# A change to a kernel

A Trainium2 kernel in Tile for eight cores. Each change is traced through the code before it is run; then its result is given, and at the end why.

## The inputs

From the reference program:

~~~python
kernel_name = 'mk_decoder_preln_d1_seqx_r4_1216a4'
~~~

The reference program's inputs, by name, type and shape, before any split over the cores:

~~~text
x: bfloat16 [4, 1024, 256]
ctx_1024: bfloat16 [4, 77, 256]
L0_attn_Wq: bfloat16 [256, 256]
L0_attn_bq: bfloat16 [256]
L0_attn_Wk: bfloat16 [256, 256]
L0_attn_bk: bfloat16 [256]
L0_attn_Wv: bfloat16 [256, 256]
L0_attn_bv: bfloat16 [256]
L0_attn_Wo: bfloat16 [256, 256]
L0_attn_bo: bfloat16 [256]
L0_attn_orf: bfloat16 [64, 16]
L0_xattn_Wq: bfloat16 [256, 256]
L0_xattn_bq: bfloat16 [256]
L0_xattn_Wk: bfloat16 [256, 256]
L0_xattn_bk: bfloat16 [256]
L0_xattn_Wv: bfloat16 [256, 256]
L0_xattn_bv: bfloat16 [256]
L0_xattn_Wo: bfloat16 [256, 256]
L0_xattn_bo: bfloat16 [256]
L0_ffn_gate_w: bfloat16 [16, 256]
L0_ffn_w_gate_up: bfloat16 [16, 256, 256]
L0_ffn_w_down: bfloat16 [16, 128, 256]
L0_ffn_shared_w_gate: bfloat16 [704, 256]
L0_ffn_shared_w_up: bfloat16 [704, 256]
L0_ffn_shared_w_down: bfloat16 [256, 704]
L0_ffn_shared_gate_w: bfloat16 [1, 256]
~~~

## The kernel

This version passes the check below.

~~~python
from contextlib import ExitStack
import concourse.bass as bass
import concourse.tile as tile
from concourse import mybir
from concourse.libnrt import ArmIdentity
from concourse.kernels.custom_comms.operand import get_peer_info
BF = mybir.dt.bfloat16
F32 = mybir.dt.float32
U32 = mybir.dt.uint32
ALU = mybir.AluOpType
ACTF = mybir.ActivationFunctionType
AX = mybir.AxisListType
POOL = mybir.EngineType.Pool
SP = mybir.EngineType.SP
NT = 4
GROUPS = [list(range(8))]
def input_shard_spec():
    return {
        "x": (("core_a", "core_b"), "hbm", None),
        "ctx_1024": (("core_a", "core_b"), None, None),
    }
def kernel(tc, ins, outs):
    nc = tc.nc
    comm = ExitStack()
    consts = tc.sbuf_pool(name="consts", bufs=1)
    work = tc.sbuf_pool(name="work", bufs=2)
    psum = tc.psum_pool(name="psum", bufs=2)
    dram = tc.tile_pool(name="dram", bufs=1, space=bass.MemoryType.DRAM)
    with consts as cp, work as wp, psum as pp, dram as dp, tc.manual_schedule():
        _body(tc, nc, ins, outs[0], comm, cp, wp, pp, dp)
def _body(tc, nc, ins, out, comm, cp, wp, pp, dp):
    def const(shape, dt, name):
        return cp.tile(shape, dt, name=name)
    def mmps(name="mm"):
        return pp.tile([128, 512], F32, name=name, tag="mm", bufs=4)
    def trps(name="tr"):
        return pp.tile([128, 1024], BF, name=name, tag="mm", bufs=4)
    def axps(name="ax"):
        return pp.tile([128, 512], F32, name=name, tag="aux", bufs=2)
    def axtr(name="axt"):
        return pp.tile([128, 1024], BF, name=name, tag="aux", bufs=2)
    resb = [pp.tile([128, 2, 256], F32, name=f"res{k}", tag=f"res{k}", bufs=1) for k in range(2)]
    def res(t):
        return resb[t % 2][:, t // 2, :]
    def mm(o, lhsT, rhs, start, stop=True):
        nc.tensor.matmul(o, lhsT=lhsT, rhs=rhs, start=start, stop=stop, skip_group_check=True)
    x_sb = const([128, NT, 256], BF, "x_sb")
    xin = ins["x"].rearrange("b n d -> (b n) d").rearrange("(t p) d -> p t d", p=128)
    def load_w(name, eng):
        t = const([128, 2, 256], BF, "w_" + name)
        eng.dma_start(t[:], ins[name].rearrange("(c p) i -> p c i", p=128))
        return t
    def load_col(name, eng):
        t = const([128, 2], BF, "c_" + name)
        eng.dma_start(t[:], ins[name].rearrange("(c p) -> p c", p=128))
        return t
    def load_row_b(name, eng):
        t = const([128, 256], BF, "r_" + name)
        eng.dma_start(t[:], ins[name].rearrange("(o n) -> o n", o=1).broadcast_to([128, 256]))
        return t
    nc.sync.dma_start(x_sb[:, 0:2, :], xin[:, 0:2, :])
    nc.scalar.dma_start(x_sb[:, 2:4, :], xin[:, 2:4, :])
    orf_n = const([64, 16], BF, "orf_n")
    nc.scalar.dma_start(orf_n[:], ins["L0_attn_orf"][:, :])
    nc.scalar.preload_act_table_set("natural_log_exp_and_others")
    wk_n = load_w("L0_attn_Wk", nc.sync)
    wv_n = load_w("L0_attn_Wv", nc.sync)
    bk_c = load_col("L0_attn_bk", nc.scalar)
    wq_n = load_w("L0_attn_Wq", nc.sync)
    bq_c = load_col("L0_attn_bq", nc.sync)
    bv_b = load_row_b("L0_attn_bv", nc.sync)
    wo_n = load_w("L0_attn_Wo", nc.sync)
    xwk = load_w("L0_xattn_Wk", nc.sync)
    ctx = const([77, 256], BF, "ctx")
    nc.sync.dma_start(ctx[:], ins["ctx_1024"].rearrange("b n d -> (b n) d"))
    xbk_c = load_col("L0_xattn_bk", nc.sync)
    xbv_c = load_col("L0_xattn_bv", nc.sync)
    xwv = load_w("L0_xattn_Wv", nc.sync)
    xwo = load_w("L0_xattn_Wo", nc.sync)
    xwq = load_w("L0_xattn_Wq", nc.sync)
    bo_b = load_row_b("L0_attn_bo", nc.sync)
    xbq_c = load_col("L0_xattn_bq", nc.sync)
    xbo_b = load_row_b("L0_xattn_bo", nc.sync)
    gw_n = const([17, 256], BF, "gw_n")
    nc.sync.dma_start(gw_n[0:16, :], ins["L0_ffn_gate_w"][:, :])
    nc.sync.dma_start(gw_n[16:17, :], ins["L0_ffn_shared_gate_w"][:, :])
    def load_sh(name):
        t = const([128, 6, 256], BF, "s_" + name)
        src = ins[name]
        nc.sync.dma_start(t[:, 0:5, :], src[0:640, :].rearrange("(c p) i -> p c i", p=128))
        nc.sync.dma_start(t[0:64, 5, :], src[640:704, :])
        return t
    sg_n = load_sh("L0_ffn_shared_w_gate")
    su_n = load_sh("L0_ffn_shared_w_up")
    sd_n = const([128, 2, 704], BF, "sd_n")
    nc.sync.dma_start(sd_n[:], ins["L0_ffn_shared_w_down"].rearrange("(c p) f -> p c f", p=128))
    wgu = []
    wdn = []
    for g in range(4):
        t = const([128, 4, 2, 256], BF, f"wgu{g}")
        nc.sync.dma_start(
            t[:].rearrange("p e k f -> p (e k) f"),
            ins["L0_ffn_w_gate_up"][4 * g : 4 * g + 4].rearrange("e (k p) f -> p (e k) f", p=128),
        )
        wgu.append(t)
        t = const([128, 4, 256], BF, f"wdn{g}")
        nc.sync.dma_start(t[:], ins["L0_ffn_w_down"][4 * g : 4 * g + 4].rearrange("e f d -> f e d"))
        wdn.append(t)
    ones_b = const([128, 512], BF, "ones_b")
    nc.vector.memset(ones_b[:], 1.0)
    ones_f = const([128, 128], F32, "ones_f")
    nc.vector.memset(ones_f[:], 1.0)
    nhalf = const([128, 2], F32, "nhalf")
    nc.vector.memset(nhalf[:], -0.5)
    eps = const([128, 1], F32, "eps")
    nc.vector.memset(eps[:], 1e-5)
    ident = const([128, 128], BF, "ident")
    nc.gpsimd.affine_select(ident[:], ones_b[:, 0:128], pattern=[[-1, 128]], compare_op=ALU.is_equal, fill=0.0, base=0, channel_multiplier=1)
    pidx = const([128, 1], mybir.dt.int32, "pidx")
    nc.gpsimd.iota(pidx[:], pattern=[[0, 1]], base=0, channel_multiplier=1)
    pbit = const([128, 1], mybir.dt.int32, "pbit")
    nc.vector.tensor_scalar(pbit[:], pidx[:], 16, None, op0=ALU.bitwise_and)
    bm = const([128, 2], F32, "bm")
    nc.vector.tensor_scalar(bm[:, 1:2], pbit[:], 0.0625, None, op0=ALU.mult)
    nc.vector.tensor_scalar(bm[:, 0:1], bm[:, 1:2], -1.0, 1.0, op0=ALU.mult, op1=ALU.add)
    idf = const([128, 128], F32, "idf")
    nc.gpsimd.affine_select(idf[:], ones_f[:], pattern=[[-1, 128]], compare_op=ALU.is_equal, fill=0.0, base=0, channel_multiplier=1)
    pm = const([128, 2], F32, "pm")
    nc.gpsimd.affine_select(pm[:, 0:1], ones_f[:, 0:1], pattern=[[0, 1]], compare_op=ALU.is_ge, fill=0.0, base=63, channel_multiplier=-1)
    nc.gpsimd.affine_select(pm[:, 1:2], ones_f[:, 0:1], pattern=[[0, 1]], compare_op=ALU.is_ge, fill=0.0, base=-64, channel_multiplier=1)
    vaug = const([128, NT, 16, 17], BF, "vaug")
    nc.gpsimd.memset(vaug[:].rearrange("p t h d -> p (t h) d")[:, :, 16:17], 1.0)
    iot = const([128, 16], F32, "iot")
    nc.gpsimd.iota(iot[:], pattern=[[1, 16]], base=0, channel_multiplier=0, allow_small_or_imprecise_dtypes=True)
    gbuf = [const([128, 8, 256], BF, f"gbuf{t}") for t in range(NT)]
    def clear(eng, t):
        eng.memset(gbuf[t][:].rearrange("p r d -> p (r d)"), 0.0)
    bkf = const([128, 2], F32, "bkf")
    bqf = const([128, 2], F32, "bqf")
    clear(nc.gpsimd, 0)
    nc.gpsimd.tensor_copy(bkf[:], bk_c[:])
    nc.gpsimd.tensor_copy(bqf[:], bq_c[:])
    clear(nc.gpsimd, 1)
    xbkf = const([128, 2], F32, "xbkf")
    nc.gpsimd.tensor_copy(xbkf[:], xbk_c[:])
    xbvf = const([128, 2], F32, "xbvf")
    nc.gpsimd.tensor_copy(xbvf[:], xbv_c[:])
    clear(nc.gpsimd, 2)
    clear(nc.gpsimd, 3)
    bm_b = bm[:].rearrange("p (h o) -> p h o", o=1).broadcast_to([128, 2, 64])
    nbd = const([128, 2, 64], BF, "nbd")
    nc.vector.tensor_scalar(nbd[:], bm_b, -0.125, None, op0=ALU.mult)
    warm = axps("warm")
    def warm_up(n):
        for k in range(n):
            mm(warm[:], ones_b[:, 0:128], ones_b[:], True)
    def transposes_w(w, alloc):
        ps = alloc()
        for i in range(2):
            for o in range(2):
                nc.tensor.transpose(ps[:, i * 256 + o * 128 : i * 256 + (o + 1) * 128], w[:, o, i * 128 : (i + 1) * 128], ident[:])
        return ps
    def evac(name, shape, ps, fn):
        t = const(shape, BF, name)
        fn(t[:], ps)
        return t
    def evac_w(name, ps, fn):
        t = const([128, 2, 256], BF, name)
        fn(t[:].rearrange("p c o -> p (c o)"), ps[:, 0:512])
        return t
    vcopy, acopy = nc.vector.tensor_copy, nc.scalar.copy
    def ln_stats(srcs):
        n = len(srcs)
        mv = wp.tile([128, n, 2], F32, name="mv", bufs=4)
        sts = [wp.tile([128, 6], F32, name="st", bufs=8) for _ in srcs]
        for k, s in enumerate(srcs):
            nc.vector.bn_stats(sts[k][:], s)
        for k in range(n):
            nc.vector.bn_aggr(mv[:, k, :], sts[k][:])
        return mv
    def ln_rstd_act(mv):
        lv = wp.tile([128, 2], F32, name="lv", bufs=4)
        nc.scalar.activation(lv[:], mv[:, :, 1], ACTF.Ln, bias=eps[:])
        rs = wp.tile([128, 2], F32, name="rs", bufs=4)
        nc.scalar.activation(rs[:], lv[:], ACTF.Exp, scale=-0.5)
        return rs
    def ln_rstd_pow(mv):
        ve = wp.tile([128, 2], F32, name="ve", bufs=4)
        nc.vector.tensor_scalar(ve[:], mv[:, :, 1], 1e-5, None, op0=ALU.add)
        rs = wp.tile([128, 2], F32, name="rs", bufs=4)
        nc.gpsimd.tensor_tensor(rs[:], ve[:], nhalf[:], op=ALU.pow)
        return rs
    def norm_v(dst, src, mv, rs, k):
        nc.vector.tensor_scalar(dst, src, mv[:, k, 0:1], rs[:, k : k + 1], op0=ALU.subtract, op1=ALU.mult)
    xT1 = const([128, 2, 512], BF, "xT1")
    warm_up(7)
    pwk = transposes_w(wk_n, trps)
    mvs = [ln_stats([x_sb[:, 0, :], x_sb[:, 1, :]])]
    rss = [ln_rstd_act(mvs[0])]
    mvs.append(ln_stats([x_sb[:, 2, :], x_sb[:, 3, :]]))
    rss.append(ln_rstd_act(mvs[1]))
    orep = const([64, 8, 16], BF, "orep")
    vcopy(orep[:], orf_n[:].rearrange("m (o d) -> m o d", o=1).broadcast_to([64, 8, 16]))
    wkT = evac_w("wkT", pwk, acopy)
    warm_up(3)
    tp = axtr()
    nc.tensor.transpose(tp[:, 0:64], orep[:].rearrange("m h d -> m (h d)"), ident[0:64, 0:64])
    pwv = transposes_w(wv_n, trps)
    orT = const([128, 64], F32, "orT")
    xps = []
    for g in range(2):
        xn = wp.tile([128, 2, 256], BF, name="xn", bufs=2)
        for k in range(2):
            norm_v(xn[:, k, :], x_sb[:, 2 * g + k, :], mvs[g], rss[g], k)
        ps = trps()
        for tt in range(2):
            for c in range(2):
                nc.tensor.transpose(ps[:, c * 256 + tt * 128 : c * 256 + (tt + 1) * 128], xn[:, tt, c * 128 : (c + 1) * 128], ident[:])
        xps.append(ps)
        if g == 0:
            acopy(xT1[:, :, 0:256], ps[:, 0:512].rearrange("p (c n) -> p c n", c=2))
            wvT = evac_w("wvT", pwv, acopy)
    vcopy(xT1[:, :, 256:512], xps[1][:, 0:512].rearrange("p (c n) -> p c n", c=2))
    nc.vector.tensor_scalar(orT[:], tp[:, 0:64], 0.5, None, op0=ALU.mult)
    obd = const([128, 2, 64], BF, "obd")
    nc.vector.tensor_tensor(obd[:], orT[:].rearrange("p (o m) -> p o m", o=1).broadcast_to([128, 2, 64]), bm_b, op=ALU.mult)
    obd2 = obd[:].rearrange("p h m -> p (h m)")
    nbd2 = nbd[:].rearrange("p h m -> p (h m)")
    kT = const([128, 2, 512], BF, "kT")
    k2T = const([128, 2, 512], BF, "k2T")
    qT = const([128, 2, 512], BF, "qT")
    q2T = const([128, 2, 512], BF, "q2T")
    kp = [mmps(f"kp{c}") for c in range(2)]
    for g in range(2):
        gs = slice(g * 256, (g + 1) * 256)
        for c in range(2):
            for i in range(2):
                mm(kp[c][:, gs], wkT[:, i, c * 128 : (c + 1) * 128], xT1[:, i, gs], g == 0 and i == 0, i == 1)
    nc.scalar.activation(kT[:, 0, :], kp[0][:], ACTF.Identity, bias=bkf[:, 0:1])
    nc.vector.tensor_scalar(kT[:, 1, :], kp[1][:], bkf[:, 1:2], None, op0=ALU.add)
    nc.vector.tensor_tensor(k2T[:, 0, :], kT[:, 0, :], kT[:, 0, :], op=ALU.mult)
    nc.scalar.activation(k2T[:, 1, :], kT[:, 1, :], ACTF.Square)
    vp = [resb[h][:].rearrange("p t d -> p (t d)") for h in range(2)]
    for h in range(2):
        for tt in range(2):
            t = 2 * h + tt
            for i in range(2):
                mm(vp[h][:, tt * 256 : (tt + 1) * 256], xT1[:, i, t * 128 : (t + 1) * 128], wvT[:, i, :], tt == 0 and i == 0, i == 1)
        nc.vector.tensor_tensor(
            vaug[:, 2 * h : 2 * h + 2, :, 0:16], vp[h].rearrange("p (t h d) -> p t h d", t=2, h=16),
            bv_b[:].rearrange("p (o h d) -> p o h d", o=1, h=16).broadcast_to([128, 2, 16, 16]), op=ALU.add,
        )
    kphi = const([128, 2, 4, 4, 128], BF, "kphi")
    kvp = axps("kvp")
    def k_feat(ps, p, rgs, cts):
        for c, tt in cts:
            ts = slice((2 * p + tt) * 128, (2 * p + tt + 1) * 128)
            for k, (a, b) in enumerate(((kT, obd2), (k2T, nbd2))):
                for rg in rgs:
                    rs = slice(32 * rg, 32 * rg + 32)
                    q = (2 * c + tt) * 128
                    mm(ps[rg][:, q : q + 128], a[rs, c, ts], b[rs, :], c == 0 and tt == 0 and k == 0, k == 1)
    def k_exp(ps, p, rg):
        nc.scalar.activation(kphi[:, p, rg, :, :].rearrange("p q m -> p (q m)"), ps[rg][:], ACTF.Exp)
    def kv_sum(p, rg):
        for tt in range(2):
            for c in range(2):
                j = 4 * c + rg
                mm(kvp[:, j * 34 : (j + 1) * 34], kphi[:, p, rg, 2 * c + tt, :],
                   vaug[:, 2 * p + tt, 2 * j : 2 * j + 2, :].rearrange("p h d -> p (h d)"), False, p == 1 and tt == 1)
    eps6 = [const([128, 128], BF, f"eps6{k}") for k in range(2)]
    nc.gpsimd.memset(eps6[0][:], 9.98377799987793e-07)
    nc.gpsimd.memset(eps6[1][:], 1e-06 - 9.98377799987793e-07)
    def kv_eps(k):
        for t in range(NT):
            mm(kvp[:, 0:272], eps6[k][:], vaug[:, t, :, :].rearrange("p h d -> p (h d)"), k == 0 and t == 0, False)
    kv_mine = const([128, 272], BF, "kv_mine")
    def heads(ap, c, hh):
        return ap.rearrange("p (j h d) -> p j h d", j=8, h=2)[:, 4 * c : 4 * c + 4, hh, :]
    def kv_fold(c):
        for hh in range(2):
            nc.vector.tensor_scalar(heads(kv_mine[:], c, hh), heads(kvp[:, 0:272], c, hh), pm[:, hh : hh + 1], None, op0=ALU.mult)
    def q_proj(c):
        qp = resb[c][:].rearrange("p t d -> p (t d)")
        for i in range(2):
            mm(qp, wqT[:, i, c * 128 : (c + 1) * 128], xT1[:, i, :], i == 0, i == 1)
        nc.vector.tensor_scalar(qT[:, c, :], qp, bqf[:, c : c + 1], None, op0=ALU.add)
        nc.vector.tensor_tensor(q2T[:, c, :], qT[:, c, :], qT[:, c, :], op=ALU.mult)
    def transposes_2(wa, wb):
        ps = axtr()
        for k, wn in enumerate((wa, wb)):
            for i in range(2):
                for o in range(2):
                    q = k * 512 + i * 256 + o * 128
                    nc.tensor.transpose(ps[:, q : q + 128], wn[:, o, i * 128 : (i + 1) * 128], ident[:])
        return ps
    def evac_2(name, ps, fn):
        t = const([128, 2, 2, 256], BF, name)
        fn(t[:].rearrange("p k c o -> p (k c o)"), ps[:])
        return t[:, 0], t[:, 1]
    CT = [(0, 0), (0, 1), (1, 0), (1, 1)]
    kps = [mmps(f"kps{rg}") for rg in range(4)]
    k_feat(kps, 0, range(4), CT)
    pwq = axtr()
    for i in range(2):
        for o in range(2):
            nc.tensor.transpose(pwq[:, i * 256 + o * 128 : i * 256 + (o + 1) * 128], wq_n[:, o, i * 128 : (i + 1) * 128], ident[:])
    for c in range(2):
        nc.tensor.transpose(pwq[:, 512 + c * 128 : 512 + c * 128 + 77], ctx[:, c * 128 : (c + 1) * 128], ident[0:77, 0:77])
    wqT = evac_w("wqT", pwq, vcopy)
    ctxT = evac("ctxT", [128, 2, 77], pwq[:, 512:768].rearrange("p (c n) -> p c n", c=2)[:, :, 0:77], vcopy)
    kpt = [None] * 4
    for rg in range(4):
        k_exp(kps, 0, rg)
        kpt[rg] = mmps(f"kpt{rg}")
        k_feat(kpt, 1, [rg], CT)
        if rg in (1, 2):
            q_proj(rg - 1)
    w = {}
    for rg in range(4):
        k_exp(kpt, 1, rg)
    px = transposes_2(wo_n, xwk)
    woT, xwkT = evac_2("wT2", px, vcopy)
    kv_eps(0)
    kv_eps(1)
    for rg in range(4):
        kv_sum(0, rg)
    px = transposes_2(xwv, xwo)
    for rg in range(4):
        kv_sum(1, rg)
    kv_fold(0)
    kv_fold(1)
    xwvT, w["xwoT"] = evac_2("wT3", px, vcopy)
    kv_peer = const([128, 272], BF, "kv_peer")
    cc = comm.enter_context(tc.collective(replica_groups=GROUPS, shared_outs=[kv_peer[:]] + [g[:] for g in gbuf], sems=1 + NT))
    sems = cc.sems
    for arm in tc.SwitchCoreId([POOL], n=128):
        base = arm.logical - arm.logical % 8
        rank = arm.logical % 8
        dst = _arm_of(base + (rank ^ 1))
        info = get_peer_info(arm.pa, dst.pa)
        cc.remote_dma(kv_peer[:], kv_mine[:], remote_sem=sems[NT], pid=info.peer_pid, routing_id=info.peer_routing_id, dma_engine_mask=info.peer_dma_mask)
        cc.wait_inc(sems[NT], info.peer_dma_mask.bit_count(), acquire=[kv_peer[:]])
    qphi = [const([128, 4, 2, 256], BF, f"qphi{g}") for g in range(2)]
    qps = [None, None]
    def q_feat(g):
        gs = slice(g * 256, (g + 1) * 256)
        qps[g] = [mmps(f"qps{rg}") for rg in range(4)]
        for c in range(2):
            for k, (a, b) in enumerate(((qT, obd2), (q2T, nbd2))):
                for rg in range(4):
                    rs = slice(32 * rg, 32 * rg + 32)
                    mm(qps[g][rg][:, c * 256 : (c + 1) * 256], b[rs, :], a[rs, c, gs], c == 0 and k == 0, k == 1)
    def q_exp(g, rg):
        nc.scalar.activation(qphi[g][:, rg, :, :].rearrange("p c n -> p (c n)"), qps[g][rg][:], ACTF.Exp)
    q_feat(0)
    for rg in range(4):
        q_exp(0, rg)
    q_feat(1)
    for rg in range(4):
        q_exp(1, rg)
    def p_split(nm, wT, bias):
        ps = axps()
        hi = const([128, 2, 77], BF, nm + "h")
        lo = const([128, 2, 77], BF, nm + "l")
        for o in range(2):
            for i in range(2):
                mm(ps[:, o * 128 : o * 128 + 77], wT[:, i, o * 128 : (o + 1) * 128], ctxT[:, i, :], o == 0 and i == 0, i == 1)
        f = const([128, 2, 77], F32, nm + "f")
        for o in range(2):
            nc.vector.tensor_scalar(f[:, o, :], ps[:, o * 128 : o * 128 + 77], bias[:, o : o + 1], None, op0=ALU.add)
        nc.gpsimd.tensor_copy(hi[:], f[:])
        nc.gpsimd.tensor_tensor(lo[:], f[:], hi[:], op=ALU.subtract)
        w[nm] = (hi, lo)
    def p_mT():
        ps = axps()
        for o in range(2):
            for k in range(2):
                for c in range(2):
                    mm(ps[:, o * 128 : o * 128 + 77], xwq[:, c, o * 128 : (o + 1) * 128], w["xk"][k][:, c, :], o == 0 and c == 0 and k == 0, c == 1 and k == 1)
        for k in range(2):
            for c in range(2):
                mm(ps[0:1, 256:333], xbq_c[:, c : c + 1], w["xk"][k][:, c, :], False, c == 1 and k == 1)
        w["mT"] = evac("mT", [128, 2, 77], ps[:, 0:256].rearrange("p (c n) -> p c n", c=2)[:, :, 0:77], vcopy)
        w["kb"] = evac("kb", [1, 77], ps[0:1, 256:333], vcopy)
    def p_gT():
        ps = axtr()
        for c in range(2):
            nc.tensor.transpose(ps[:, c * 32 : c * 32 + 17], gw_n[:, c * 128 : (c + 1) * 128], ident[0:17, 0:17])
        w["gT"] = evac("gT", [128, 2, 17], ps[:, 0:64].rearrange("p (c n) -> p c n", c=2)[:, :, 0:17], vcopy)
    p_split("xk", xwkT, xbkf)
    p_split("xv", xwvT, xbvf)
    for t in range(NT):
        mm(res(t), ident[:], x_sb[:, t, :], t < 2, False)
        mm(res(t), ident[:], bo_b[:], False, False)
    def p_sh(wn, dst, i, fn, alloc=axtr):
        ps = alloc()
        for o in range(6):
            m = 128 if o < 5 else 64
            nc.tensor.transpose(ps[:, o * 128 : o * 128 + m], wn[0:m, o, i * 128 : (i + 1) * 128], ident[0:m, 0:m])
        fn(dst[:, i, :], ps[:, 0:704])
    sgT = const([128, 2, 704], BF, "sgT")
    suT = const([128, 2, 704], BF, "suT")
    sdT = const([128, 6, 256], BF, "sdT")
    p_sh(sg_n, sgT, 0, vcopy)
    p_sh(sg_n, sgT, 1, vcopy)
    p_mT()
    p_gT()
    kvt = const([128, 272], BF, "kvt")
    nc.vector.tensor_tensor(kvt[:], kv_mine[:], kv_peer[:], op=ALU.add)
    kve = const([128, 272], BF, "kve")
    nc.vector.tensor_scalar(kve[:], kvt[:], 1e-6, None, op0=ALU.mult)
    st = [{}, {}]
    sig = [const([128, 2], F32, f"sig{g}") for g in range(2)]
    cbb = [const([128, 16, 256], BF, f"cbb{g}") for g in range(2)]
    xT3 = [None, None]
    def tt_s(tt):
        return slice(tt * 128, (tt + 1) * 128)
    def c1(g, alloc):
        s = st[g]
        s["nd"] = []
        for tt in range(2):
            ps = alloc("nd")
            for j in range(8):
                mm(ps[:, j * 34 : (j + 1) * 34], qphi[g][:, j % 4, j // 4, tt_s(tt)], kvt[:, j * 34 : (j + 1) * 34], j == 0, False)
            mm(ps[:, 0:272], ones_b[:, 0:128], kve[:], False, True)
            s["nd"].append(ps)
    def c2(g, tts=(0, 1)):
        s = st[g]
        if 0 in tts:
            s["at"] = wp.tile([128, 2, 16, 16], BF, name="at", bufs=2)
        for tt in tts:
            nd = s["nd"][tt][:, 0:272].rearrange("p (h d) -> p h d", h=16)
            rd = wp.tile([128, 16, 1], F32, name="rd", bufs=2)
            nc.vector.reciprocal(rd[:], nd[:, :, 16:17])
            nc.vector.tensor_tensor(s["at"][:, tt], nd[:, :, 0:16], rd[:].broadcast_to([128, 16, 16]), op=ALU.mult)
    def c3(g):
        s = st[g]
        tp = trps()
        for tt in range(2):
            for c in range(2):
                nc.tensor.transpose(tp[:, c * 256 + tt * 128 : c * 256 + (tt + 1) * 128], s["at"][:, tt].rearrange("p h d -> p (h d)")[:, c * 128 : (c + 1) * 128], ident[:])
        s["atp"] = tp
    def c3e(g, fn):
        s = st[g]
        tp = s["atp"]
        s["atT"] = wp.tile([128, 2, 256], BF, name="atT", bufs=2)
        fn(s["atT"][:].rearrange("p c n -> p (c n)"), tp[:, 0:512])
    def c4(g):
        s = st[g]
        for tt in range(2):
            for c in range(2):
                mm(res(2 * g + tt), s["atT"][:, c, tt_s(tt)], woT[:, c, :], False, c == 1)
    def l1(g):
        st[g]["mv"] = ln_stats([res(2 * g), res(2 * g + 1)])
    def l2(g, pow_):
        st[g]["rs"] = (ln_rstd_pow if pow_ else ln_rstd_act)(st[g]["mv"])
    def l3(g):
        s = st[g]
        nm = wp.tile([128, 1], F32, name="nmr", bufs=4)
        nc.vector.scalar_tensor_tensor(nm[:], s["mv"][:, 1, 0:1], -1.0, s["rs"][:, 1:2], op0=ALU.mult, op1=ALU.mult)
        s["xn"] = wp.tile([128, 2, 256], F32, name="xnf", bufs=2)
        norm_v(s["xn"][:, 0, :], res(2 * g), s["mv"], s["rs"], 0)
        nc.scalar.activation(s["xn"][:, 1, :], res(2 * g + 1), ACTF.Identity, bias=nm[:], scale=s["rs"][:, 1:2])
    def l4(g, name):
        s = st[g]
        ps = mmps()
        for tt in range(2):
            for c in range(2):
                nc.tensor.transpose(ps[:, c * 256 + tt * 128 : c * 256 + (tt + 1) * 128], s["xn"][:, tt, c * 128 : (c + 1) * 128], idf[:])
        s["hi2"] = const([128, 2, 256], BF, f"{name}h{g}")
        s["lo2"] = const([128, 2, 256], BF, f"{name}l{g}")
        s["lnp"] = ps
    def l4e(g, fn):
        s = st[g]
        s["hi"], s["lo"] = s["hi2"], s["lo2"]
        fn(s["hi"][:].rearrange("p c n -> p (c n)"), s["lnp"][:])
    def l5(g):
        s = st[g]
        nc.vector.tensor_tensor(s["lo"][:].rearrange("p c n -> p (c n)"), s["lnp"][:], s["hi"][:].rearrange("p c n -> p (c n)"), op=ALU.subtract)
    def s1(g):
        s = st[g]
        ps = mmps()
        for tt in range(2):
            sc = ps[:, tt * 128 : tt * 128 + 77]
            for i in range(2):
                mm(sc, s["hi"][:, i, tt_s(tt)], w["mT"][:, i, :], tt == 0 and i == 0, False)
            mm(sc, ones_b[0:1, 0:128], w["kb"][:], False, True)
        s["sc"] = ps[:, 0:256].rearrange("p (t n) -> p t n", t=2)[:, :, 0:77]
    def s1m(g):
        s = st[g]
        mx = wp.tile([128, 2], F32, name="mx", bufs=2)
        nc.vector.tensor_reduce(mx[:], s["sc"], axis=AX.X, op=ALU.max)
        s["nm"] = wp.tile([128, 2], F32, name="nm", bufs=2)
        nc.vector.tensor_scalar(s["nm"][:], mx[:], -0.0625, None, op0=ALU.mult)
    def s2(g):
        s = st[g]
        ex = wp.tile([128, 2, 77], F32, name="ex", bufs=2)
        sm = wp.tile([128, 2], F32, name="sm", bufs=2)
        for tt in range(2):
            nc.scalar.activation(ex[:, tt, :], s["sc"][:, tt, :], ACTF.Exp, bias=s["nm"][:, tt : tt + 1], scale=0.0625, accum_out=sm[:, tt : tt + 1])
        s["ex"], s["sm"] = ex, sm
    def s2n(g):
        s = st[g]
        ex, sm = s["ex"], s["sm"]
        rc = wp.tile([128, 2, 1], F32, name="rc", bufs=2)
        nc.vector.reciprocal(rc[:], sm[:].rearrange("p (t o) -> p t o", o=1))
        s["pr"] = wp.tile([128, 2, 77], BF, name="pr", bufs=2)
        nc.vector.tensor_tensor(s["pr"][:], ex[:], rc[:].broadcast_to([128, 2, 77]), op=ALU.mult)
    def s3a(g, ks=("hi", "lo")):
        s = st[g]
        for k in ks:
            for tt in range(2):
                for i in range(2):
                    mm(res(2 * g + tt), s[k][:, i, tt_s(tt)], w["xwoT"][:, i, :], False, False)
    def s3(g):
        s = st[g]
        tp = trps()
        for tt in range(2):
            nc.tensor.transpose(tp[0:77, tt_s(tt)], s["pr"][:, tt, :], ident[:])
        s["pTp"] = tp
    def s3e(g):
        s = st[g]
        tp = s["pTp"]
        s["pT"] = wp.tile([77, 256], BF, name="pT", bufs=2)
        acopy(s["pT"][:], tp[0:77, 0:256])
    def s4(g):
        for tt in range(2):
            mm(res(2 * g + tt), st[g]["pT"][:, tt_s(tt)], w["vwo"][:], False, True)
    def r1(g):
        s = st[g]
        ps = mmps()
        n = 0
        for k in ("hi", "lo"):
            for tt in range(2):
                for i in range(2):
                    mm(ps[:, tt * 32 : tt * 32 + 17], s[k][:, i, tt_s(tt)], w["gT"][:, i, :], n == 0, k == "lo" and i == 1)
                    n += 1
        s["lgp"] = ps
    def r2(g):
        s = st[g]
        lg = wp.tile([128, 2, 17], F32, name="lg", bufs=2)
        vcopy(lg[:], s["lgp"][:, 0:64].rearrange("p (t n) -> p t n", t=2)[:, :, 0:17])
        m8 = wp.tile([128, 2, 8], F32, name="m8", bufs=2)
        i8 = wp.tile([128, 2, 8], U32, name="i8", bufs=2)
        for tt in range(2):
            nc.vector.max(m8[:, tt, :], lg[:, tt, 0:16])
        dz = wp.tile([128, 2, 2], F32, name="dz", bufs=2)
        nc.vector.tensor_tensor(dz[:, 0, :], m8[:, :, 0], m8[:, :, 1], op=ALU.subtract)
        vcopy(dz[:, 1, :], lg[:, :, 16])
        s["th"] = wp.tile([128, 2, 2], F32, name="th", bufs=2)
        nc.scalar.activation(s["th"][:], dz[:], ACTF.Tanh, scale=0.5)
        for tt in range(2):
            nc.vector.max_index(i8[:, tt, :], m8[:, tt, :], lg[:, tt, 0:16])
        s["ixf"] = wp.tile([128, 2, 2], F32, name="ixf", bufs=2)
        vcopy(s["ixf"][:].rearrange("p k t -> p t k"), i8[:, :, 0:2])
    def r3(g):
        s = st[g]
        th = s["th"]
        wg = wp.tile([128, 2, 2], F32, name="wg", bufs=2)
        nc.vector.tensor_scalar(wg[:, 0, :], th[:, 0, :], 0.5, 0.5, op0=ALU.mult, op1=ALU.add)
        nc.vector.tensor_scalar(wg[:, 1, :], th[:, 0, :], -0.5, 0.5, op0=ALU.mult, op1=ALU.add)
        nc.vector.tensor_scalar(sig[g][:], th[:, 1, :], 0.5, 0.5, op0=ALU.mult, op1=ALU.add)
        cmb = wp.tile([128, 2, 2, 16], F32, name="cmb", bufs=2)
        nc.vector.tensor_tensor(
            cmb[:], iot[:].rearrange("p (a b e) -> p a b e", a=1, b=1).broadcast_to([128, 2, 2, 16]),
            s["ixf"][:].rearrange("p k (t o) -> p k t o", o=1).broadcast_to([128, 2, 2, 16]), op=ALU.is_equal,
        )
        nc.vector.tensor_tensor(cmb[:], cmb[:], wg[:].rearrange("p k (t o) -> p k t o", o=1).broadcast_to([128, 2, 2, 16]), op=ALU.mult)
        s["comb"] = wp.tile([128, 2, 16], BF, name="comb", bufs=2)
        nc.vector.tensor_tensor(s["comb"][:], cmb[:, 0], cmb[:, 1], op=ALU.add)
    def r4(g):
        s = st[g]
        tp = trps()
        for tt in range(2):
            nc.tensor.transpose(tp[0:16, tt_s(tt)], s["comb"][:, tt, :], ident[:])
        combT = wp.tile([16, 256], BF, name="combT", bufs=2)
        vcopy(combT[:], tp[0:16, 0:256])
        comb_d = dp.tile([16, 256], BF, name=f"comb_d{g}")
        nc.sync.dma_start(comb_d[:], combT[:])
        for q in range(2):
            nc.sync.dma_start(
                cbb[g][:, 8 * q : 8 * q + 8, :].rearrange("p e n -> p (e n)"),
                comb_d[8 * q : 8 * q + 8, :].rearrange("(o e) n -> o (e n)", o=1).broadcast_to([128, 2048]),
            )
    def p_vwo():
        ps = axps()
        for k in range(2):
            for c in range(2):
                mm(ps[0:77, 0:256], w["xv"][k][:, c, :], w["xwoT"][:, c, :], c == 0 and k == 0, False)
        mm(ps[0:77, 0:256], ident[0:77, 0:77], xbo_b[0:77, :], False, True)
        w["vwp"] = ps
    def p_vwo_e(fn):
        w["vwo"] = evac("vwo", [77, 256], w["vwp"][0:77, 0:256], fn)
    def p_sd(h, fn):
        ps = axtr()
        for jj in range(3):
            j = 3 * h + jj
            m = 128 if j < 5 else 64
            for c in range(2):
                nc.tensor.transpose(ps[0:m, jj * 256 + c * 128 : jj * 256 + (c + 1) * 128], sd_n[:, c, j * 128 : j * 128 + m], ident[:])
        if h == 0:
            fn(sdT[:, 0:3, :].rearrange("p j d -> p (j d)"), ps[:, 0:768])
        else:
            fn(sdT[:, 3:5, :].rearrange("p j d -> p (j d)"), ps[:, 0:512])
            fn(sdT[0:64, 5, :], ps[0:64, 512:768])
    c1(0, axps)
    p_sh(su_n, suT, 0, acopy, trps)
    p_sh(su_n, suT, 1, acopy, trps)
    c2(0)
    c3(0)
    c3e(0, acopy)
    c1(1, mmps)
    c4(0)
    c2(1)
    c3(1)
    l1(0)
    l2(0, False)
    c3e(1, vcopy)
    p_vwo()
    c4(1)
    l3(0)
    p_vwo_e(acopy)
    l4(0, "xT2")
    l4e(0, acopy)
    l1(1)
    s1(0)
    l5(0)
    s1m(0)
    l2(1, False)
    s3a(0, ("hi", "lo"))
    s2(0)
    l3(1)
    s2n(0)
    s3(0)
    s3e(0)
    l4(1, "xT2")
    s4(0)
    l4e(1, acopy)
    s1(1)
    l1(0)
    l2(0, True)
    p_sd(0, acopy)
    p_sd(1, acopy)
    s1m(1)
    l5(1)
    s2(1)
    l3(0)
    nc.scalar.preload_act_table_set("silu_and_others")
    l4(0, "xT3")
    l4e(0, vcopy)
    xT3[0] = st[0]["hi"]
    pend = []
    def ffn_up(g, lg_w, lu_w, m, comb_ap, down):
        pg = mmps("pg")
        for i in range(2):
            mm(pg[0:m, 0:256], lg_w(i), xT3[g][:, i, :], i == 0, i == 1)
        for i in range(2):
            mm(pg[0:m, 256:512], lu_w(i), xT3[g][:, i, :], False, i == 1)
        sg = wp.tile([128, 256], BF, name="sg", bufs=4)
        nc.scalar.activation(sg[0:m, :], pg[0:m, 0:256], ACTF.Silu)
        if comb_ap is not None:
            sc = wp.tile([128, 256], BF, name="sc", bufs=4)
            nc.vector.tensor_tensor(sc[0:m, :], sg[0:m, :], comb_ap, op=ALU.mult)
        else:
            sc = sg
        hT = wp.tile([128, 256], BF, name="hT", bufs=4)
        nc.vector.tensor_tensor(hT[0:m, :], pg[0:m, 256:512], sc[0:m, :], op=ALU.mult)
        pend.append((hT, m, down))
        if len(pend) > 2:
            ffn_down()
    def ffn_down():
        hT, m, down = pend.pop(0)
        down(hT, m)
    sacc = [None, None]
    def shared(g, j):
        m = 128 if j < 5 else 64
        if j == 0:
            sacc[g] = axps(f"sacc{g}")
        def down(hT, m):
            for tt in range(2):
                mm(sacc[g][:, tt * 256 : (tt + 1) * 256], hT[0:m, tt_s(tt)], sdT[0:m, j, :], j == 0 and tt == 0, j == 5)
        ffn_up(g, lambda i: sgT[:, i, j * 128 : j * 128 + m], lambda i: suT[:, i, j * 128 : j * 128 + m], m, None, down)
    def expert(g, e):
        q, r = divmod(e, 4)
        def down(hT, m):
            for tt in range(2):
                mm(res(2 * g + tt), hT[:, tt_s(tt)], wdn[q][:, r, :], False, e == 15)
        ffn_up(g, lambda i: wgu[q][:, r, i, 0:128], lambda i: wgu[q][:, r, i, 128:256], 128, cbb[g][:, e, :], down)
    yo = [const([128, 256], BF, f"yo{t}") for t in range(NT)]
    outv = out.rearrange("b n d -> (b n) d").rearrange("(r t p) d -> p r t d", r=8, t=NT)
    ssc = [const([128, 256], F32, f"ssc{t}") for t in range(NT)]
    def shared_scale(g):
        for tt in range(2):
            nc.scalar.mul(ssc[2 * g + tt][:], sacc[g][:, tt * 256 : (tt + 1) * 256], sig[g][:, tt : tt + 1])
    def finish(g):
        for t in (2 * g, 2 * g + 1):
            nc.vector.tensor_tensor(yo[t][:], res(t), ssc[t][:], op=ALU.add)
        for arm in tc.SwitchCoreId([POOL], n=128):
            base = arm.logical - arm.logical % 8
            rank = arm.logical % 8
            if rank != 0:
                dst = _arm_of(base)
                info = get_peer_info(arm.pa, dst.pa)
                for t in (2 * g, 2 * g + 1):
                    cc.remote_dma(gbuf[t][:, rank, :], yo[t][:], remote_sem=sems[t], pid=info.peer_pid, routing_id=info.peer_routing_id, dma_engine_mask=info.peer_dma_mask)
            else:
                for t in (2 * g, 2 * g + 1):
                    n = 0
                    for r in range(1, 8):
                        src = _arm_of(base + r)
                        n += get_peer_info(src.pa, arm.pa).peer_dma_mask.bit_count()
                    cc.wait_inc(sems[t], n, acquire=[gbuf[t][:]])
        if g == 1:
            comm.close()
        for t in (2 * g, 2 * g + 1):
            nc.scalar.dma_start(outv[:, 0, t, :], yo[t][:])
        for t in (2 * g, 2 * g + 1):
            nc.sync.dma_start(outv[:, 1:8, t, :], gbuf[t][:, 1:8, :])
    shared(0, 0)
    s2n(1)
    shared(0, 1)
    l5(0)
    s3(1)
    s3e(1)
    s3a(1)
    r1(0)
    shared(0, 2)
    s4(1)
    r2(0)
    l1(1)
    l2(1, True)
    shared(0, 3)
    r3(0)
    l3(1)
    r4(0)
    shared(0, 4)
    l4(1, "xT3")
    l4e(1, acopy)
    xT3[1] = st[1]["hi"]
    l5(1)
    shared(0, 5)
    r1(1)
    shared(1, 0)
    r2(1)
    r3(1)
    shared(1, 1)
    r4(1)
    for j in range(2, 6):
        shared(1, j)
    for e in range(16):
        expert(0, e)
        if e == 2:
            shared_scale(0)
    expert(1, 0)
    expert(1, 1)
    shared_scale(1)
    finish(0)
    for e in range(2, 16):
        expert(1, e)
    ffn_down()
    ffn_down()
    finish(1)
_ARMS = {}
def _arm_of(logical):
    if not _ARMS:
        for k in range(128):
            a = ArmIdentity(k, n=128)
            _ARMS[a.logical] = a
    return _ARMS[logical]
~~~

## The check

Each version is built for the chip and then run in the instruction-level simulator with its race detector on. The run must end, and the outputs must be finite and agree with the reference within bounds. A version can fail by a data race, a semaphore race, a deadlock, NaN or inf, wrong values, a read of memory that it has not written, or a refusal by the build. The simulator fills memory that was never written with NaN and refuses most reads of bytes that still belong to an earlier tile. Tile gives a tile its slot at its first write; tiles of one tag take their slots in the order in which the code first writes them, while other ready work may be reordered; a deadlock over slots is found when the kernel is built.

## Change 1, to the kernel above

~~~diff
--- before.py
+++ after.py
@@ -206,6 +206,7 @@
     tp = axtr()
     nc.tensor.transpose(tp[:, 0:64], orep[:].rearrange("m h d -> m (h d)"), ident[0:64, 0:64])
     pwv = transposes_w(wv_n, trps)
+    pwq = transposes_w(wq_n, axtr)
     orT = const([128, 64], F32, "orT")
     xps = []
     for g in range(2):
@@ -221,6 +222,7 @@
             acopy(xT1[:, :, 0:256], ps[:, 0:512].rearrange("p (c n) -> p c n", c=2))
             wvT = evac_w("wvT", pwv, acopy)
     vcopy(xT1[:, :, 256:512], xps[1][:, 0:512].rearrange("p (c n) -> p c n", c=2))
+    wqT = evac_w("wqT", pwq, vcopy)
     nc.vector.tensor_scalar(orT[:], tp[:, 0:64], 0.5, None, op0=ALU.mult)
     obd = const([128, 2, 64], BF, "obd")
     nc.vector.tensor_tensor(obd[:], orT[:].rearrange("p (o m) -> p o m", o=1).broadcast_to([128, 2, 64]), bm_b, op=ALU.mult)
@@ -246,10 +248,19 @@
             t = 2 * h + tt
             for i in range(2):
                 mm(vp[h][:, tt * 256 : (tt + 1) * 256], xT1[:, i, t * 128 : (t + 1) * 128], wvT[:, i, :], tt == 0 and i == 0, i == 1)
+    qp = [axps(f"qp{c}") for c in range(2)]
+    for c in range(2):
+        for i in range(2):
+            mm(qp[c][:], wqT[:, i, c * 128 : (c + 1) * 128], xT1[:, i, :], i == 0, i == 1)
+    for c in range(2):
+        nc.vector.tensor_scalar(qT[:, c, :], qp[c][:], bqf[:, c : c + 1], None, op0=ALU.add)
+    for h in range(2):
         nc.vector.tensor_tensor(
             vaug[:, 2 * h : 2 * h + 2, :, 0:16], vp[h].rearrange("p (t h d) -> p t h d", t=2, h=16),
             bv_b[:].rearrange("p (o h d) -> p o h d", o=1, h=16).broadcast_to([128, 2, 16, 16]), op=ALU.add,
         )
+    for c in range(2):
+        nc.vector.tensor_tensor(q2T[:, c, :], qT[:, c, :], qT[:, c, :], op=ALU.mult)
     kphi = const([128, 2, 4, 4, 128], BF, "kphi")
     kvp = axps("kvp")
     def k_feat(ps, p, rgs, cts):
@@ -267,25 +278,23 @@
             for c in range(2):
                 j = 4 * c + rg
                 mm(kvp[:, j * 34 : (j + 1) * 34], kphi[:, p, rg, 2 * c + tt, :],
-                   vaug[:, 2 * p + tt, 2 * j : 2 * j + 2, :].rearrange("p h d -> p (h d)"), False, p == 1 and tt == 1)
-    eps6 = [const([128, 128], BF, f"eps6{k}") for k in range(2)]
-    nc.gpsimd.memset(eps6[0][:], 9.98377799987793e-07)
-    nc.gpsimd.memset(eps6[1][:], 1e-06 - 9.98377799987793e-07)
-    def kv_eps(k):
+                   vaug[:, 2 * p + tt, 2 * j : 2 * j + 2, :].rearrange("p h d -> p (h d)"), p == 0 and rg == 0 and tt == 0 and c == 0, p == 1 and tt == 1)
+    vsm = const([128, 272], F32, "vsm")
+    def kv_eps():
+        vsp = resb[0][:].rearrange("p t d -> p (t d)")
         for t in range(NT):
-            mm(kvp[:, 0:272], eps6[k][:], vaug[:, t, :, :].rearrange("p h d -> p (h d)"), k == 0 and t == 0, False)
+            mm(vsp[:, 0:272], ones_b[:, 0:128], vaug[:, t, :, :].rearrange("p h d -> p (h d)"), t == 0, t == NT - 1)
+        for hh in range(2):
+            nc.vector.tensor_scalar(
+                vsm[:].rearrange("p (j h d) -> p j h d", j=8, h=2)[:, :, hh, :], vsp[:, 0:272].rearrange("p (j h d) -> p j h d", j=8, h=2)[:, :, hh, :],
+                1e-6, pm[:, hh : hh + 1], op0=ALU.mult, op1=ALU.mult,
+            )
     kv_mine = const([128, 272], BF, "kv_mine")
-    def heads(ap, c, hh):
-        return ap.rearrange("p (j h d) -> p j h d", j=8, h=2)[:, 4 * c : 4 * c + 4, hh, :]
-    def kv_fold(c):
+    def heads(ap, hh):
+        return ap.rearrange("p (j h d) -> p j h d", j=8, h=2)[:, :, hh, :]
+    def kv_fold():
         for hh in range(2):
-            nc.vector.tensor_scalar(heads(kv_mine[:], c, hh), heads(kvp[:, 0:272], c, hh), pm[:, hh : hh + 1], None, op0=ALU.mult)
-    def q_proj(c):
-        qp = resb[c][:].rearrange("p t d -> p (t d)")
-        for i in range(2):
-            mm(qp, wqT[:, i, c * 128 : (c + 1) * 128], xT1[:, i, :], i == 0, i == 1)
-        nc.vector.tensor_scalar(qT[:, c, :], qp, bqf[:, c : c + 1], None, op0=ALU.add)
-        nc.vector.tensor_tensor(q2T[:, c, :], qT[:, c, :], qT[:, c, :], op=ALU.mult)
+            nc.vector.scalar_tensor_tensor(heads(kv_mine[:], hh), heads(kvp[:, 0:272], hh), pm[:, hh : hh + 1], heads(vsm[:], hh), op0=ALU.mult, op1=ALU.add)
     def transposes_2(wa, wb):
         ps = axtr()
         for k, wn in enumerate((wa, wb)):
@@ -298,38 +307,49 @@
         t = const([128, 2, 2, 256], BF, name)
         fn(t[:].rearrange("p k c o -> p (k c o)"), ps[:])
         return t[:, 0], t[:, 1]
+    qphi = [const([128, 4, 2, 256], BF, f"qphi{g}") for g in range(2)]
+    qps = [[None] * 4, [None] * 4]
+    def q_feat(g, rgs):
+        gs = slice(g * 256, (g + 1) * 256)
+        for rg in rgs:
+            qps[g][rg] = mmps(f"qps{rg}")
+        for c in range(2):
+            for k, (a, b) in enumerate(((qT, obd2), (q2T, nbd2))):
+                for rg in rgs:
+                    rs = slice(32 * rg, 32 * rg + 32)
+                    mm(qps[g][rg][:, c * 256 : (c + 1) * 256], b[rs, :], a[rs, c, gs], c == 0 and k == 0, k == 1)
+    def q_exp(g, rg):
+        nc.scalar.activation(qphi[g][:, rg, :, :].rearrange("p c n -> p (c n)"), qps[g][rg][:], ACTF.Exp)
     CT = [(0, 0), (0, 1), (1, 0), (1, 1)]
     kps = [mmps(f"kps{rg}") for rg in range(4)]
     k_feat(kps, 0, range(4), CT)
-    pwq = axtr()
-    for i in range(2):
-        for o in range(2):
-            nc.tensor.transpose(pwq[:, i * 256 + o * 128 : i * 256 + (o + 1) * 128], wq_n[:, o, i * 128 : (i + 1) * 128], ident[:])
-    for c in range(2):
-        nc.tensor.transpose(pwq[:, 512 + c * 128 : 512 + c * 128 + 77], ctx[:, c * 128 : (c + 1) * 128], ident[0:77, 0:77])
-    wqT = evac_w("wqT", pwq, vcopy)
-    ctxT = evac("ctxT", [128, 2, 77], pwq[:, 512:768].rearrange("p (c n) -> p c n", c=2)[:, :, 0:77], vcopy)
-    kpt = [None] * 4
+    kpt = [mmps(f"kpt{rg}") for rg in range(4)]
+    w = {}
     for rg in range(4):
         k_exp(kps, 0, rg)
-        kpt[rg] = mmps(f"kpt{rg}")
-        k_feat(kpt, 1, [rg], CT)
-        if rg in (1, 2):
-            q_proj(rg - 1)
-    w = {}
+    k_feat(kpt, 1, (0, 1), CT)
     for rg in range(4):
         k_exp(kpt, 1, rg)
+    kv_eps()
+    k_feat(kpt, 1, (2, 3), CT)
+    for rg in range(4):
+        kv_sum(0, rg)
+    q_feat(0, (0, 1))
+    q_exp(0, 0)
+    q_exp(0, 1)
     px = transposes_2(wo_n, xwk)
     woT, xwkT = evac_2("wT2", px, vcopy)
-    kv_eps(0)
-    kv_eps(1)
-    for rg in range(4):
-        kv_sum(0, rg)
-    px = transposes_2(xwv, xwo)
     for rg in range(4):
         kv_sum(1, rg)
-    kv_fold(0)
-    kv_fold(1)
+    kv_fold()
+    q_feat(0, (2, 3))
+    q_exp(0, 2)
+    q_exp(0, 3)
+    psc = axtr()
+    for c in range(2):
+        nc.tensor.transpose(psc[:, c * 128 : c * 128 + 77], ctx[:, c * 128 : (c + 1) * 128], ident[0:77, 0:77])
+    ctxT = evac("ctxT", [128, 2, 77], psc[:, 0:256].rearrange("p (c n) -> p c n", c=2)[:, :, 0:77], vcopy)
+    px = transposes_2(xwv, xwo)
     xwvT, w["xwoT"] = evac_2("wT3", px, vcopy)
     kv_peer = const([128, 272], BF, "kv_peer")
     cc = comm.enter_context(tc.collective(replica_groups=GROUPS, shared_outs=[kv_peer[:]] + [g[:] for g in gbuf], sems=1 + NT))
@@ -341,24 +361,12 @@
         info = get_peer_info(arm.pa, dst.pa)
         cc.remote_dma(kv_peer[:], kv_mine[:], remote_sem=sems[NT], pid=info.peer_pid, routing_id=info.peer_routing_id, dma_engine_mask=info.peer_dma_mask)
         cc.wait_inc(sems[NT], info.peer_dma_mask.bit_count(), acquire=[kv_peer[:]])
-    qphi = [const([128, 4, 2, 256], BF, f"qphi{g}") for g in range(2)]
-    qps = [None, None]
-    def q_feat(g):
-        gs = slice(g * 256, (g + 1) * 256)
-        qps[g] = [mmps(f"qps{rg}") for rg in range(4)]
-        for c in range(2):
-            for k, (a, b) in enumerate(((qT, obd2), (q2T, nbd2))):
-                for rg in range(4):
-                    rs = slice(32 * rg, 32 * rg + 32)
-                    mm(qps[g][rg][:, c * 256 : (c + 1) * 256], b[rs, :], a[rs, c, gs], c == 0 and k == 0, k == 1)
-    def q_exp(g, rg):
-        nc.scalar.activation(qphi[g][:, rg, :, :].rearrange("p c n -> p (c n)"), qps[g][rg][:], ACTF.Exp)
-    q_feat(0)
-    for rg in range(4):
-        q_exp(0, rg)
-    q_feat(1)
-    for rg in range(4):
-        q_exp(1, rg)
+    q_feat(1, (0, 1))
+    q_exp(1, 0)
+    q_exp(1, 1)
+    q_feat(1, (2, 3))
+    q_exp(1, 2)
+    q_exp(1, 3)
     def p_split(nm, wT, bias):
         ps = axps()
         hi = const([128, 2, 77], BF, nm + "h")
@@ -569,8 +577,14 @@
         nc.vector.tensor_tensor(cmb[:], cmb[:], wg[:].rearrange("p k (t o) -> p k t o", o=1).broadcast_to([128, 2, 2, 16]), op=ALU.mult)
         s["comb"] = wp.tile([128, 2, 16], BF, name="comb", bufs=2)
         nc.vector.tensor_tensor(s["comb"][:], cmb[:, 0], cmb[:, 1], op=ALU.add)
-    def r4(g):
-        s = st[g]
+    def r4(g, n_pe):
+        s = st[g]
+        for e in range(0, n_pe, 2):
+            ps = axps("cb")
+            for k in range(2):
+                for tt in range(2):
+                    mm(ps[:, k * 256 + tt * 128 : k * 256 + (tt + 1) * 128], s["comb"][:, tt, e + k : e + k + 1].broadcast_to([128, 128]), ident[:], k == 0 and tt == 0, True)
+            acopy(cbb[g][:, e : e + 2, :].rearrange("p e n -> p (e n)"), ps[:])
         tp = trps()
         for tt in range(2):
             nc.tensor.transpose(tp[0:16, tt_s(tt)], s["comb"][:, tt, :], ident[:])
@@ -578,10 +592,11 @@
         vcopy(combT[:], tp[0:16, 0:256])
         comb_d = dp.tile([16, 256], BF, name=f"comb_d{g}")
         nc.sync.dma_start(comb_d[:], combT[:])
-        for q in range(2):
+        h = n_pe + (16 - n_pe) // 2
+        for a, b in ((n_pe, h), (h, 16)):
             nc.sync.dma_start(
-                cbb[g][:, 8 * q : 8 * q + 8, :].rearrange("p e n -> p (e n)"),
-                comb_d[8 * q : 8 * q + 8, :].rearrange("(o e) n -> o (e n)", o=1).broadcast_to([128, 2048]),
+                cbb[g][:, a:b, :].rearrange("p e n -> p (e n)"),
+                comb_d[a:b, :].rearrange("(o e) n -> o (e n)", o=1).broadcast_to([128, (b - a) * 256]),
             )
     def p_vwo():
         ps = axps()
@@ -606,50 +621,48 @@
             fn(sdT[0:64, 5, :], ps[0:64, 512:768])
     c1(0, axps)
     p_sh(su_n, suT, 0, acopy, trps)
-    p_sh(su_n, suT, 1, acopy, trps)
     c2(0)
     c3(0)
     c3e(0, acopy)
+    p_sh(su_n, suT, 1, acopy, trps)
     c1(1, mmps)
     c4(0)
     c2(1)
     c3(1)
     l1(0)
     l2(0, False)
+    l3(0)
     c3e(1, vcopy)
     p_vwo()
-    c4(1)
-    l3(0)
-    p_vwo_e(acopy)
     l4(0, "xT2")
     l4e(0, acopy)
-    l1(1)
+    p_vwo_e(acopy)
+    c4(1)
     s1(0)
     l5(0)
     s1m(0)
-    l2(1, False)
     s3a(0, ("hi", "lo"))
     s2(0)
-    l3(1)
+    l1(1)
+    l2(1, False)
     s2n(0)
     s3(0)
     s3e(0)
-    l4(1, "xT2")
     s4(0)
-    l4e(1, acopy)
-    s1(1)
     l1(0)
     l2(0, True)
-    p_sd(0, acopy)
-    p_sd(1, acopy)
+    l3(1)
+    l4(1, "xT2")
+    l4e(1, acopy)
+    p_sd(0, vcopy)
+    s1(1)
+    l3(0)
     s1m(1)
-    l5(1)
     s2(1)
-    l3(0)
-    nc.scalar.preload_act_table_set("silu_and_others")
     l4(0, "xT3")
     l4e(0, vcopy)
     xT3[0] = st[0]["hi"]
+    nc.scalar.preload_act_table_set("silu_and_others")
     pend = []
     def ffn_up(g, lg_w, lu_w, m, comb_ap, down):
         pg = mmps("pg")
@@ -718,46 +731,42 @@
         for t in (2 * g, 2 * g + 1):
             nc.sync.dma_start(outv[:, 1:8, t, :], gbuf[t][:, 1:8, :])
     shared(0, 0)
+    p_sd(1, vcopy)
     s2n(1)
+    l5(1)
     shared(0, 1)
     l5(0)
     s3(1)
     s3e(1)
+    shared(0, 2)
+    r1(0)
+    r2(0)
     s3a(1)
-    r1(0)
-    shared(0, 2)
+    shared(0, 3)
     s4(1)
-    r2(0)
-    l1(1)
-    l2(1, True)
-    shared(0, 3)
     r3(0)
-    l3(1)
-    r4(0)
     shared(0, 4)
-    l4(1, "xT3")
-    l4e(1, acopy)
-    xT3[1] = st[1]["hi"]
-    l5(1)
     shared(0, 5)
-    r1(1)
-    shared(1, 0)
-    r2(1)
-    r3(1)
-    shared(1, 1)
-    r4(1)
-    for j in range(2, 6):
-        shared(1, j)
+    r4(0, 6)
+    steps = {
+        0: lambda: (l1(1), l2(1, True)), 2: lambda: l3(1), 4: lambda: (l4(1, "xT3"), l4e(1, acopy)), 5: lambda: l5(1),
+        6: lambda: r1(1), 7: lambda: r2(1), 8: lambda: r3(1), 10: lambda: r4(1, 0),
+    }
     for e in range(16):
         expert(0, e)
+        if e in steps:
+            steps[e]()
+    xT3[1] = st[1]["hi"]
+    for j in range(6):
+        shared(1, j)
+        if j == 1:
+            shared_scale(0)
+        if j == 2:
+            finish(0)
+    for e in range(16):
+        expert(1, e)
         if e == 2:
-            shared_scale(0)
-    expert(1, 0)
-    expert(1, 1)
-    shared_scale(1)
-    finish(0)
-    for e in range(2, 16):
-        expert(1, e)
+            shared_scale(1)
     ffn_down()
     ffn_down()
     finish(1)
~~~

### Trace

1. The hunks, in order.
 - `pwq = transposes_w(wq_n, axtr)` moves up (tag aux), and its `wqT` evacuation follows `xT1`.
 - `qp[0..1]` come from `axps` (aux). The `qT`, `vaug` and `q2T` writes are reordered.
 - `kvp` is opened by `kv_sum(0, 0)`. `kv_eps` goes to `resb[0]` and `vsm`. `kv_fold` becomes two `scalar_tensor_tensor` instructions.
 - `q_feat` takes row-group lists (tag mm, 4 slots).
 - The k phase is rewritten: four `kpt` tiles are named at once, and `k_feat` for p=1 is split into (0, 1) and (2, 3).
 - `ctxT` gets its own `psc` (aux).
 - `r4(g, n_pe)` adds matmul broadcasts into `cbb` (aux "cb") and narrower DMAs.
 - The layer-phase calls are reordered. Group 1's norm and routing move into `steps` during `expert(0, e)`, and `finish(0)` comes after `shared(1, 2)`.

2. Aux slots, early part. The order of first writes is warm, tp, pwq, qp0, qp1, kvp. Could one wait for a reader issued behind it? pwq needs warm's slot, whose last writer `warm_up(3)` is earlier. qp0 and qp1 need the slots of tp and pwq: tp is read by `orT` and pwq by `wqT`, both written before the qp matmuls. kvp takes qp0's slot after the `qT[:, 0, :]` read. No circle forms.

3. `wqT` reads come from `evac_w("wqT", pwq, vcopy)`, which covers columns 0:512, all four transposes. `qT` is written from `qp[c]` for c=0 and c=1, and `q2T` afterwards. Both halves exist before any `q_feat`.

4. `kvp` accumulation. The first matmul is p=0, rg=0, tt=0, c=0, j=0, with start true, which clears the bits of the whole bank. Next comes c=1, j=4 at columns 136:170 with start false and bits clear, so it overwrites. With p=1 all eight j ranges add. The Trainium skill's PSUM page describes exactly this idiom, one first flag per bank with disjoint columns. Bits stay right for all 272 columns.

5. `kv_eps` writes `resb[0]` columns 0:272, which held `vp[0]`. The `vaug` add for h=0 reads `vp[0]` and is written earlier, so the dependency is on one tile and is tracked. It needs `vaug` for t=0..3, both h passes, also earlier. `vsm` is 1e-6 times the token sum, masked by `pm`. The fold adds it after masking kvp, with one PSUM input per instruction. `kv_mine` therefore holds the same sum as before.

6. The k phase, by hand. `kpt = [mmps(f"kpt{rg}") for rg in range(4)]` names four tiles; none has a slot yet. kps0..kps3 hold all four mm slots after `k_feat(kps, 0, range(4), CT)`. `for rg in range(4): k_exp(kps, 0, rg)` reads all four.

7. Then `k_feat(kpt, 1, (0, 1), CT)` runs. Its inner loop is `for rg in rgs`, so the writes are to `ps[0]` and `ps[1]` only: kpt0 and kpt1, columns 0:512 over the four (c, tt) pairs. Nothing writes kpt2 or kpt3.

8. The next lines are the kept `for rg in range(4): k_exp(kpt, 1, rg)`. Trips rg=0 and rg=1 read written banks. Does trip rg=2 have a writer? `k_exp` issues `nc.scalar.activation(kphi[:, p, rg, :, :]..., ps[rg][:], ACTF.Exp)` on `kpt[2][:]`, 512 columns. The only writer of kpt[2] is `k_feat(kpt, 1, (2, 3), CT)`, written after `kv_eps()`, hence after this read. In the old code each `k_feat(kpt, 1, [rg], CT)` stood before the second loop. The list `mmps(...)` only names tiles and writes nothing.

9. Might the schedule mend this by running the later matmul first? Dependencies follow the order of the trace: a read traced before a write gives a write-after-read edge, so the matmul goes behind the activation. The read of kpt[2] thus comes before the tile's first write, while its bytes are unwritten under that name and last belonged to a kps tile. Trip rg=3 is the same. Every schedule has it.

10. Is the damage only dead work? No: `kphi[:, 1, 2]` and `kphi[:, 1, 3]` are written nowhere else, and `kv_sum(1, 2)` and `kv_sum(1, 3)` use them. The exps of the right features never happen.

11. Remaining places, briefly. `q_feat(0, (0, 1))` and later ones are each written before their `q_exp`. `psc` follows `kv_fold`, so a freed aux slot exists. In `r4(0, 6)`, sacc0 holds one aux slot and the three cb tiles rotate through the other, each freed by its `acopy`. The DMAs cover experts 6:11 and 11:16, and with `n_pe` 0, 0:8 and 8:16.

12. Tail order. `xT3[1] = st[1]["hi"]` follows step 4's `l4e(1, acopy)`. At `shared(1, 1)` the pop is expert (0, 15)'s down, so sacc0 is complete and `shared_scale(0)` frees it before sacc1's first down at j=2. `finish(0)` at j=2 reads res(0) and res(1) after that down. `shared_scale(1)` at e=2 follows the down of `shared(1, 5)`, popped at e=1. `sdT[:, 3:5, :]` is written after `shared(0, 0)`, before its use with j=3.

13. Weighing. The tail and the slot rotation hold. The certain fault, and the earliest, is the activation over kpt[2] ahead of any write to that tile. It is met before any output value could be compared. A build-time refusal of a read from a tile with no slot is the alternative form, but the nature of the fault is a read of a tile nobody has written. The forecast is a failure by such a read.

Verdict before the run: it reads memory that it has not written, or goes out of bounds (chance of passing: 2 in 100).

### Result

The version read memory that it had not written, or went out of bounds.

~~~text
concourse.bass_interp.WorkerFailure: Worker process crashed during simulation: 1 (exit code 1), 2 (exit code 1), 3 (exit code 1), 4 (exit code 1), 5 (exit code 1), 6 (exit code 1), 7 (exit code 1), 8 (exit code 1)
Worker 1 raised RuntimeError: Attempt to read data for psum tensor kpt2_383 (id: 21) accessed memory that's potentially conflicting with
- kps2_347 (line 35, id: 17)
(The other workers' errors are in this exception's `raised`, and on stderr.)
~~~

## Trying a fix

Steps 8 and 9 found this fault. The message's kpt2_383 (id 21) is the `kpt[2]` they name, and the conflicting kps2_347 (line 35, id 17) is the earlier mm tile. The repair must put the second exp loop after both parts of `k_feat` for p=1.

~~~diff
--- before.py
+++ after.py
@@ -329,8 +329,8 @@
         k_exp(kps, 0, rg)
     k_feat(kpt, 1, (0, 1), CT)
+    kv_eps()
+    k_feat(kpt, 1, (2, 3), CT)
     for rg in range(4):
         k_exp(kpt, 1, rg)
-    kv_eps()
-    k_feat(kpt, 1, (2, 3), CT)
     for rg in range(4):
         kv_sum(0, rg)
~~~

All four kpt banks are now written before their exps, and TensorE keeps the order of change 1. The new kpt tiles wait only for the kps exps, written earlier, and `q_feat(0, (0, 1))` still follows the exps that free its slots. No tile or byte is added. The remaining risk is a fault hidden in the reordered layer phase, the `cb` broadcasts or the late `finish(0)`, where a recount of slots finds no circle. Chance of passing: 85 in 100.

The patched version passed the check.

The run confirms that the patched version passes the simulator's check; it was not run on a chip. The patch cures the fault and keeps the split of `k_feat`, with each engine's own order unchanged. The cause's "must put the second exp loop after both parts" is too strong: only the exps of `kpt[2]` and `kpt[3]` need the second part, so splitting the loop would also do.

## Why change 1 failed

The deciding rule comes from the check's description: most reads of bytes that still belong to an earlier tile are refused, this activation's among them, and a tile gets its slot at its first write. Before the change, each `k_feat(kpt, 1, [rg], CT)` stood above the second exp loop and protected it.

By the code a chip would be harmed too (not run): the activations would take the exponential of stale PSUM contents, which `kv_sum(1, 2)` and `kv_sum(1, 3)` then use.

The trace in hindsight. The forecast was right. Step 8 decided it, by finding that `kpt[2]` has no writer before its `k_exp`, and step 9 showed that no schedule mends it.

Step 12's counts hold on a recount. Each push beyond two pops the oldest, so `shared(1, 0)` pops expert (0, 14) and `shared(1, 1)` pops expert (0, 15). Its "popped at e=1" for `shared(1, 5)` also holds, since e=0 pops `shared(1, 4)`.

Step 13 kept a build refusal as an alternative form of the failure. The result settles this: the build finished and the simulator refused the read. The trace named no second fault, and the pass of the patched version showed none.

To carry over. When one call over all row groups is split into calls over subsets, and tiles are named in advance in a list, check for each kept loop that every index it reads was written by a subset call standing above it.
